# A change to a kernel

A Trainium2 kernel in raw Bass. Each change is traced through the code before it is run; then its result is given, and at the end why.

## The inputs

From the reference program:

~~~python
kernel_name = 'mk_vit_tower_cls_d1_tok_img1024_r4_28602a'
~~~

The reference program's inputs, by name, type and shape:

~~~text
x: float32 [8, 512, 256, 4]
cls_tok: float32 [1, 1, 256]
L0_tok_weight: float32 [256, 4]
L0_tok_weighted_sum: float32 [256, 256]
L0_attn_WQ: float32 [256, 256]
L0_attn_WK: float32 [256, 256]
L0_attn_WV: float32 [256, 256]
L0_attn_WO: float32 [256, 256]
L0_ffn_router_w: float32 [256, 8]
L0_ffn_router_b: float32 [8]
L0_ffn_w1: float32 [8, 256, 64]
L0_ffn_w2: float32 [8, 64, 1024]
L0_ffn_lin2_w: float32 [1024, 256]
L0_ffn_lin2_b: float32 [256]
~~~

## The kernel

This version passes the check below. Parts that the changes do not touch are left out, as marked.

~~~python
from contextlib import ExitStack
import concourse.bass as bass
from concourse import mybir
ALU = mybir.AluOpType
ACT = mybir.ActivationFunctionType
AX_X = mybir.AxisListType.X
F32 = mybir.dt.float32
BF16 = mybir.dt.bfloat16
P = 128
B, S, IN, DD = 8, 512, 256, 4
D, NH, DK = 256, 16, 16
NE, RK, F = 8, 64, 1024
NT = S // P
KX = IN * DD // P
HT = D // P
NC = NE * RK // P
NF = F // P
# ... lines 18 to 22 left out
STACK = DK * len(Q_PART)
MAX_UNITS = [(qt, h, n) for qt, n in ((0, 4), (1, 2), (2, 1), (3, 1)) for h in range(0, NH, n)]
EXP_UNITS = [[(j, 1) for j in range(4)], [(j, 1) for j in range(4)], [(0, 2), (2, 2)], [(0, 4)]]
N_EXP = 4 * sum(len(u) for u in EXP_UNITS)
S_CLS, S_MAX, S_MT, S_EXP = 0, 1, 1 + len(MAX_UNITS), 2 + len(MAX_UNITS)
S_USES = S_EXP + N_EXP
MAX_FROM = 1
SLOTS = 3
# ... lines 31 to 62 stand in the diff
BODY_USES = len(BODY_ORDER)
assert BODY_USES % SLOTS == 0 and S_USES % SLOTS == 0
OFFSET = {"pro": {u: n for n, u in enumerate(PRO_ORDER)},
          "body": {u: n + len(PRO_ORDER) for n, u in enumerate(BODY_ORDER)},
          "last": {u: n + len(PRO_ORDER) for n, u in enumerate(LAST_ORDER)},
# ... lines 68 to 72 left out
def first(b):
    return isinstance(b, int) and b == 0
# ... lines 75 to 83 left out
class Steps:
    def __init__(self, eng, sem):
        self.eng, self.sem, self.base, self.n = eng, sem, 0, 0
    def __call__(self, ins):
        self.n += 1
        ins.then_inc(self.sem, 1)
# ... lines 90 to 96 left out
def build(nc, x, cls_tok, weight, wsum, WQ, WK, WV, WO, rw, rb, w1, w2, lw, lb, out):
    ctx = ExitStack()
    with ctx:
        def sb(name, shape, dt=F32):
            return ctx.enter_context(nc.sbuf_tensor(name, shape, dt))
        def sem(name):
            return ctx.enter_context(nc.semaphore(name))
        bank = [ctx.enter_context(nc.psum_tensor(f"bank{i}", [P, 512], F32)) for i in range(8)]
        scratch = nc.dram_tensor("qk_parts", (3, 4 * P, S), BF16, kind="Internal").ap()
        ident = sb("ident", [P, P])
# ... lines 107 to 116 left out
        wtok = sb("wtok", [P, KX, D])
        wq = sb("wq", [P, HT, 2 * D])
        wv = sb("wv", [P, HT, D])
        wo = sb("wo", [P, HT, D])
        rw_sb = sb("rw_sb", [P, HT, NE])
        rb_sb = sb("rb_sb", [P, NE])
        w1_sb = sb("w1_sb", [P, HT, NE * RK])
# ... lines 124 to 130 left out
        xT = sb("xT", [P, 4, 4 * P])
        hn = sb("hn", [P, NT, D])
        hc = sb("hc", [P, NT, D])
        x1 = sb("x1", [P, NT, D])
        x1b = sb("x1b", [P, NT, D])
        z = sb("z", [P, NT, D])
        zT = sb("zT", [P, HT, S])
        aT = sb("aT", [P, HT, S])
        stats = sb("stats", [P, NT, 6])
# ... lines 140 to 143 left out
        parts = sb("parts", [P, 3, 4, S], BF16)
        qs = sb("qs", [P, NH, S], BF16)
        ks = sb("ks", [P, NH, S], BF16)
        va = sb("va", [P, NT, NH, 2 * DK])
# ... lines 148 to 151 left out
        mT = sb("mT", [P, S], BF16)
        pcls = sb("pcls", [P, NT, NH])
        ocls = sb("ocls", [P, NT, NH, DK + 1])
        pt = sb("pt", [P, 2, 4, S])
        ot = sb("ot", [P, 2, S])
# ... lines 157 to 162 stand in the diff
        cmp1 = sb("cmp1", [P, NT, NE, NE])
        cmp2 = sb("cmp2", [P, NT, NE, NE])
        rank = sb("rank", [P, NT, NE])
        mw = sb("mw", [P, NT, NE])
        tm = sb("tm", [P, 2, NE * RK])
        tT = sb("tT", [P, NC, S])
        g = sb("g", [P, 3, S])
# ... lines 170 to 173 left out
        rest = tm
# ... lines 175 to 187 left out
        z_ready = sem("z_ready")
        first_ready, second_ready, third_ready = sem("first_ready"), sem("second_ready"), sem("third_ready")
# ... lines 190 to 207 left out
        def written(eng, part, name, b):
            ps, full, free, k = d_at(part, name, b)
            eng.wait_ge(full, k + 1)
            return ps, free
        def taken(eng, part, name, b):
            ps, full, free, k = d_at(part, name, b)
            eng.wait_ge(free, k + 1)
# ... lines 215 to 218 left out
        def score_taken(eng, n, b):
            ps, full, free, k = s_at(n, b)
            eng.wait_ge(free, k + 1)
        block = ctx.enter_context(nc.Block())
        @block.sync
        def _(sp):
# ... lines 225 to 230 left out
            def stack(b):
                wait(sp, scr_r, 2 * len(Q_PART) * 16 * b)
                for p, ready in enumerate((first_ready, second_ready, third_ready)):
                    sp.wait_ge(ready, 4 * b + 4)
                    sp.dma_start(scratch[p].rearrange("(a r) t -> r a t", r=P), parts[:, p, :, :]).then_inc(scr_w, 16)
# ... lines 236 to 249 left out
            sp.dma_start(hc[:, 0, :], cls_tok[0].broadcast_to([P, D])).then_inc(cls_in, 16)
            load_x(0, 0)
            load_x(0, 1)
            sp.dma_start(wq[:, :, 0:D], WQ.rearrange("(k p) n -> p k n", p=P)).then_inc(attn_w, 16)
            sp.dma_start(wq[:, :, D:2 * D], WK.rearrange("(k p) n -> p k n", p=P)).then_inc(attn_w, 16)
            sp.dma_start(wv[:, :, :], WV.rearrange("(k p) n -> p k n", p=P)).then_inc(attn_w, 16)
            sp.dma_start(wo[:, :, :], WO.rearrange("(k p) n -> p k n", p=P)).then_inc(attn_w, 16)
            sp.dma_start(rw_sb[:, :, :], rw.rearrange("(k p) n -> p k n", p=P)).then_inc(ffn_in, 16)
            sp.dma_start(rb_sb[:, :], rb.rearrange("(a n) -> a n", a=1).broadcast_to([P, NE])).then_inc(ffn_in, 16)
            for k in range(HT):
                sp.dma_start(w1_sb[:, k, :].rearrange("p (e r) -> p e r", r=RK),
                             w1[:, k * P:(k + 1) * P, :].rearrange("e p r -> p e r")).then_inc(ffn_in, 16)
            sp.dma_start(bias[:, :], lb.rearrange("(a n) -> a n", a=1).broadcast_to([P, D])).then_inc(last_bias, 16)
# ... lines 263 to 287 left out
        def _(pool):
# ... lines 289 to 327 left out
            def third_parts(b, tiles):
                for j in tiles:
                    pool.wait_ge(second_ready, 4 * b + j + 1)
                    if j == 0:
                        wait(pool, scr_w, 48 * b)
                    G.tensor_tensor(parts[:, 2, j, :], rest[:, j % 2, :], parts[:, 1, j, :], ALU.subtract).then_inc(third_ready, 1)
            def cls_values(b):
                pool.wait_ge(pcls_ready, b + 1)
                if first(b):
                    pool.wait_ge(vcls_ready, 2)
                wait(pool, num_ready, 4 * b)
                G.tensor_tensor(ocls[:, :, :, :],
                                pcls[:, :, :].rearrange("p t (h a) -> p t h a", a=1).broadcast_to([P, NT, NH, DK + 1]),
# ... lines 341 to 347 stand in the diff
                G.tensor_tensor(x1b[:, 0:tiles, :], x1[:, 0:tiles, :],
                                bias[:, :].rearrange("p (a d) -> p a d", a=1).broadcast_to([P, tiles, D]),
                                ALU.add).then_inc(x1b_ready, 1)
            rsqrt(0, 1)
            rsqrt(1, NT)
# ... lines 353 to 370 left out
        def _(act):
            A = nc.scalar
            def copy(part, name, b, dst, src):
                ps, free = written(act, part, name, b)
                A.activation(dst, src(ps), ACT.Copy).then_inc(free, 1)
            def first_part(part, b, nb, i):
                if i == 0:
                    wait(act, scr_w, 48 * nb)
                ps, free = written(act, part, ("qk", i), b)
# ... lines 380 to 413 stand in the diff
                        wait(act, lin_full, b)
                    else:
                        act.wait_ge(g_used, (NF - 1) * b + f - 2)
                    ps, free = written(act, part, ("w2", f), b)
                    A.activation(g[:, f % 3, 0:n], ps[:, 0:n], ACT.Gelu).then_inc(free, 1)
            def exps(b, c):
# ... lines 420 to 423 left out
                    wait(act, pv_used, (CHUNKS - 4) * b + (NT - 1) * q + kt + 1)
                n = S - P * (c % NT)
                for u, j, w in units_of(c):
                    ps, free = scored(act, u, b)
                    A.activation(pt[:, c % 2, j:j + w, 0:n], ps[:, 0:w * n].rearrange("p (h n) -> p h n", h=w),
# ... lines 429 to 435 stand in the diff
                gelus(part, b, n)
                act.wait_ge(cs_ready, b + 1)
                wait(act, ocls_ready, b)
                A.activation(pcls[:, :, :], cs[:, :, :], ACT.Exp, scale=DK ** -0.5).then_inc(pcls_ready, 1)
# ... lines 440 to 457 left out
        def _(dve):
            V = nc.vector
            step = Steps(dve, dve_step)
            def layer_norm(n, src, tiles, meanwhile=None):
                even, odd = stats[:, 0:tiles, 0:3], stats[:, 0:tiles, 3:6]
                mean, dif, var = mv[:, 0, 0:tiles], mv[:, 1, 0:tiles], mv[:, 2, 0:tiles]
                V.tensor_tensor(mean, even[:, :, 1], odd[:, :, 1], ALU.add)
                V.tensor_tensor(dif, even[:, :, 1], odd[:, :, 1], ALU.subtract)
                step(V.tensor_tensor(var, even[:, :, 2], odd[:, :, 2], ALU.add))
                V.tensor_scalar(mean, mean, 0.5, None, ALU.mult)
                V.tensor_scalar(var, var, 1.0 / D, EPS, ALU.mult, ALU.add)
                step(V.scalar_tensor_tensor(out=dif, in0=dif, scalar=0.25, in1=dif, op0=ALU.mult, op1=ALU.mult))
                V.tensor_tensor(veps[:, 0:tiles], var, dif, ALU.add).then_inc(var_ready, 1)
                if meanwhile:
                    meanwhile()
                dve.wait_ge(rstd_ready, n + 1)
                for t in range(tiles):
                    ins = V.tensor_scalar(z[:, t, :], src[:, t, :], mv[:, 0, t:t + 1], rstd[:, t:t + 1], ALU.subtract, ALU.mult)
                ins.then_inc(z_ready, 1)
            def copy(part, name, b, dst, src):
                ps, free = written(dve, part, name, b)
                V.tensor_copy(dst, src(ps)).then_inc(free, 1)
            def take_x(part, b, t, half):
                copy(part, ("xt", t, half), b, xT[:, 2 * (t % 2) + half, :], lambda ps: ps[:, :])
            def take_h(part, b, t):
                if part != "pro" and t == 0:
                    dve.wait_ge(hc_ready, b + 1)
                copy(part, ("tok", t), b, hn[:, t, :], lambda ps: ps[:, 0:D])
                taken(dve, part, ("tok", t), b)
                step(V.bn_stats(stats[:, t, :], hn[:, t, :]))
            def split(part, b, nb, j):
                dve.wait_ge(first_ready, 4 * nb + j + 1)
# ... lines 490 to 497 stand in the diff
            def normalise(part, b, q):
                if q == 0:
                    dve.wait_ge(ocls_ready, b + 1)
                ps, free = written(dve, part, ("bt", q), b)
                group = ps[:, :].rearrange("p (t h d) -> p t h d", t=NT, h=4)
                wait(dve, at_ready, 4 * b + q)
                V.tensor_tensor(num[:, :, :, :], group[:, :, :, 0:DK + 1], ocls[:, :, 4 * q:4 * q + 4, :], ALU.add).then_inc(free, 1)
                taken(dve, part, ("bt", q), b)
                V.reciprocal(rden[:, :, :], num[:, :, :, DK]).then_inc(num_ready, 1)
                dve.wait_ge(num_ready, 4 * b + q + 1)
                o = at[:, :, 4 * DK * q:4 * DK * (q + 1)].rearrange("p t (h d) -> p t h d", h=4)
                r = rden[:, :, :].rearrange("p t (h a) -> p t h a", a=1).broadcast_to([P, NT, 4, DK])
                V.tensor_tensor(o, num[:, :, :, 0:DK], r, ALU.mult).then_inc(at_ready, 1)
            def router(part, b, j, tiles):
                ps, free = written(dve, part, ("rt",), b)
                logits = ps[:, 0:tiles * NE].rearrange("p (t e) -> p t e", e=NE)
                own_lg = lg[:, 0:tiles, :]
                def over_experts(a):
                    return a[:, 0:tiles].rearrange("p (t a) -> p t a", a=1).broadcast_to([P, tiles, NE])
                bias_lg = rb_sb[:, :].rearrange("p (a e) -> p a e", a=1).broadcast_to([P, tiles, NE])
                if first(j):
                    dve.wait_ge(ffn_in, 64)
                step(V.tensor_tensor(own_lg, logits, bias_lg, ALU.add))
                step(V.tensor_reduce(lmax[:, 0:tiles], own_lg, AX_X, ALU.max))
                V.tensor_tensor(own_lg, own_lg, over_experts(lmax), ALU.subtract).then_inc(free, 1)
# ... lines 523 to 533 left out
                step(V.tensor_tensor(eq, eq, low, ALU.mult))
                step(V.tensor_tensor(gt, gt, eq, ALU.add))
                step(V.tensor_reduce(rank[:, 0:tiles, :], gt, AX_X, ALU.add))
                step(V.scalar_tensor_tensor(out=mw[:, 0:tiles, :], in0=rank[:, 0:tiles, :], scalar=2.0,
# ... lines 538 to 563 stand in the diff
                if new:
                    dve.wait_ge(third_ready, 4 * j + 4)
                router(part, b, j, tiles)
                for t in range(tiles):
                    if t >= 2:
                        written(dve, part, ("tt", t - 2), b)
                    ps, free = written(dve, part, ("w1", t), b)
                    V.tensor_tensor(tm[:, t % 2, :].rearrange("p (e r) -> p e r", r=RK), ps[:, :].rearrange("p (e r) -> p e r", r=RK),
                                    mw[:, t, :].rearrange("p (e a) -> p e a", a=1).broadcast_to([P, NE, RK]), ALU.mult).then_inc(free, 1)
            def finish(b, tiles):
                dve.wait_ge(lin_full, b + 1)
                dve.wait_ge(x1b_ready, b + 1)
                for t in range(tiles):
                    V.tensor_tensor(x1b[:, t, :], bank[3 + t // 2][:, D * (t % 2):D * (t % 2 + 1)], x1b[:, t, :], ALU.add).then_inc(out_ready, 1)
            def maxima(b):
                ps, free = scored(dve, S_CLS, b)
                wait(dve, pcls_ready, b)
                V.tensor_copy(cs[:, :, :], ps[:, 0:NT * NH].rearrange("p (t h) -> p t h", h=NH)).then_inc(free, 1)
                for i, (qt, h, w) in enumerate(MAX_UNITS):
                    n = P * (qt + 1)
                    ps, free = scored(dve, S_MAX + i, b)
                    V.tensor_reduce(top[:, qt, h:h + w], ps[:, 0:w * n].rearrange("p (h n) -> p h n", h=w), AX_X, ALU.max).then_inc(free, 1)
# ... lines 586 to 594 left out
            def max_rows(b):
                ps, free = scored(dve, S_MT, b)
                V.tensor_copy(mT[STACK:P, :], ps[STACK:P, :]).then_inc(free, 1)
                score_taken(dve, S_MT, b)
                for q in range(4):
                    V.tensor_copy(qs[STACK:P, 4 * q:4 * q + 4, :],
                                  mT[STACK:P, :].rearrange("p (a t) -> p a t", a=1).broadcast_to([P - STACK, 4, S])).then_inc(qs_max, 1)
            def turn(part, b, tiles, new=True):
                maxima(b)
                max_rows(b)
# ... lines 605 to 623 stand in the diff
            dve.wait_ge(cls_in, 16)
            step(V.bn_stats(stats[:, 0, :], hc[:, 0, :]))
            layer_norm(0, hc, 1)
            V.memset(va[:, :, :, DK:DK + 1], 1.0)
            V.memset(va[:, :, :, DK + 1:2 * DK], 0.0).then_inc(va_set, 1)
            V.memset(vcls[:, :, DK:DK + 1], 1.0).then_inc(vcls_ready, 1)
            V.tensor_copy(ks[STACK:P, :, :], select[STACK:P, :].rearrange("p (h a) -> p h a", a=1).broadcast_to([P - STACK, NH, S])).then_inc(stack_set, 1)
            taken(dve, "pro", ("wrep",), 0)
            for k in range(KX):
                ps, free = written(dve, "pro", ("wtok", k), 0)
                V.tensor_tensor(wtok[:, k, :], ps[:, 0:D], wrep, ALU.mult).then_inc(free, 1)
            taken(dve, "pro", ("ck",), 0)
            for ht in range(HT):
                ins = V.tensor_scalar(kblk[:, ht, :], headmask[:, ht, :], kc[:, ht:ht + 1], None, ALU.mult)
            ins.then_inc(kblk_ready, 1)
            taken(dve, "pro", ("cv",), 0)
            V.tensor_copy(at[:, 0, :].rearrange("p (h d) -> p h d", d=DK), vcls[:, :, 0:DK]).then_inc(vcls_ready, 1)
            for t in range(NT):
                take_x("pro", 0, t, 0)
# ... lines 643 to 648 stand in the diff
            per = step.n - before
            with dve.Fori(1, B - 1) as b:
                step.loop(b - 1, per)
                turn("body", b, NT)
# ... lines 653 to 656 left out
        def _(pe):
            T = nc.tensor
            def d_bank(part, name, b):
                ps, full, free, k = d_at(part, name, b)
                wait(pe, free, k)
                return ps, full
            def s_bank(n, b):
                ps, full, free, k = s_at(n, b)
                wait(pe, free, k)
                return ps, full
            def transpose_tiles(part, name, b, src, tiles):
                for ht in range(HT):
                    ps, full = d_bank(part, (name, ht), b)
                    for t in range(tiles):
                        ins = T.transpose(ps[:, t * P:(t + 1) * P], src[:, t, ht * P:(ht + 1) * P], ident[:, :])
                    ins.then_inc(full, 1)
            def xt(part, b, t, half):
                nb = 0 if part == "pro" else b + 1
                if half == 0:
                    pe.wait_ge(x_full[t % 2], 32 * nb + 16 * (t // 2) + 16)
                ps, full = d_bank(part, ("xt", t, half), b)
# ... lines 678 to 699 stand in the diff
                pe.wait_ge(ot_ready, 4 * b + q + 1)
                ps, full = d_bank(part, ("bt", q), b)
                for t in range(NT):
                    ins = T.transpose(ps[:, t * P:(t + 1) * P], ot[:, q % 2, t * P:(t + 1) * P], ident[:, :])
                ins.then_inc(full, 1)
# ... lines 705 to 712 stand in the diff
                for c in range(NC):
# ... lines 714 to 770 stand in the diff
                        taken(pe, tail_of(b)[0], ("tt", t), tail_of(b)[1])
                    if first(b):
                        pe.wait_ge(ffn_w, 32)
                ps, full = d_bank(part, ("w2", f), b)
                for c in range(NC):
                    ins = T.matmul(ps[:, 0:n], w2_sb[:, c, f * P:(f + 1) * P], tT[:, c, 0:n], start=(c == 0), stop=(c == NC - 1),
                                   skip_group_check=True)
                    if c < NC - 1:
                        between()
                ins.then_inc(full, 1)
                between()
            def ffn_out(part, b, f, n, between=lambda: None):
                taken(pe, part, ("w2", f), b)
                if f == 0:
                    wait(pe, ot_ready, 4 * b)
                for t in range(n // P):
                    ins = T.matmul(bank[3 + t // 2][:, D * (t % 2):D * (t % 2 + 1)], g[:, f % 3, t * P:(t + 1) * P], lw_sb[:, f, :],
                                   start=(f == 0 and t % 2 == 0), stop=(f == NF - 1), skip_group_check=True)
                    if t < n // P - 1:
                        between()
                ins.then_inc(g_used if f < NF - 1 else lin_full, 1)
                between()
            def cls_scores(b):
                ps, full = s_bank(S_CLS, b)
                part, turn_ = brought_up(b)
# ... lines 796 to 806 stand in the diff
                ps, full = s_bank(S_MAX + i, b)
                if i == 0:
                    pe.wait_ge(scr_r, 2 * len(Q_PART) * 16 * (b + 1))
                for j in range(w):
                    T.matmul(ps[:, j * n:(j + 1) * n], qs[0:STACK, h0 + j, qt * P:(qt + 1) * P], ks[0:STACK, h0 + j, 0:n],
                             start=True, stop=False, skip_group_check=True)
                    ins = T.matmul(ps[:, (j + 1) * n - P:(j + 1) * n], identb[:, :], maskq[:, :],
                                   start=False, stop=True, skip_group_check=True)
                ins.then_inc(full, 1)
            def turn_maxima(b):
                pe.wait_ge(mhl_ready, b + 1)
                ps, full = s_bank(S_MT, b)
                for t in range(NT):
                    ins = T.matmul(ps[STACK:P, t * P:(t + 1) * P], mhl[:, t, :], identb[:, :], start=True, stop=True)
                ins.then_inc(full, 1)
            def exp_unit(b, c, u, j, w):
                kt, n = c % NT, S - P * (c % NT)
                ps, full = s_bank(u, b)
                for i in range(w):
# ... lines 826 to 828 left out
                    ins = T.matmul(ps[:, i * n:i * n + P], identb[:, :], maskk[:, :], start=False, stop=True, skip_group_check=True)
                ins.then_inc(full, 1)
            def values(b, c):
                q, kt = c // NT, c % NT
                n = S - P * kt
                for u, _, _ in units_of(c):
                    score_taken(pe, u, b)
                if kt == 0:
                    if q < 2:
                        pe.wait_ge(out_ready, 4 * b + 1)
                    else:
                        pe.wait_ge(ot_ready, 4 * b + q - 1)
                for j in range(4):
# ... lines 842 to 898 stand in the diff
                tail(part, b, new, NT)
            pe.wait_ge(consts, CONSTS)
            pe.wait_ge(identb_ready, 1)
            pe.wait_ge(tok_w, 32)
            for i in range(HT):
                ps, full = d_bank("pro", ("ws", i), 0)
                for a in range(HT):
                    ins = T.transpose(ps[:, a * P:(a + 1) * P], ws_sb[:, a, i * P:(i + 1) * P], ident[:, :])
                ins.then_inc(full, 1)
            ps, full = d_bank("pro", ("wt",), 0)
            for a in range(HT):
                ins = T.transpose(ps[0:DD, a * P:(a + 1) * P], w_sb[:, a, :], ident[:, :])
            ins.then_inc(full, 1)
            taken(pe, "pro", ("wt",), 0)
            ps, full = d_bank("pro", ("wrep",), 0)
            T.matmul(ps[:, 0:D], spread4[:, :], wT[:, :], start=True, stop=True).then_inc(full, 1)
            both("pro", "ws", 0)
            for k in range(KX):
                ps, full = d_bank("pro", ("wtok", k), 0)
                T.matmul(ps[:, 0:D], spread[:, k % 4, :], wsT[:, k // 4, :], start=True, stop=True).then_inc(full, 1)
            pe.wait_ge(z_ready, 1)
            transpose_tiles("pro", "czt", 0, z, 1)
# ... lines 921 to 923 left out
            for ht in range(HT):
                for k in range(HT):
                    ins = T.matmul(ps[:, ht * P:(ht + 1) * P], wq[:, k, D + ht * P:D + (ht + 1) * P], zT[:, k, 0:P],
                                   start=(k == 0), stop=(k == HT - 1))
            ins.then_inc(full, 1)
            project("pro", ("cv",), 0, lambda k: zT[:, k, 0:P], lambda k: wv[:, k, :], D)
            for i in range(KX):
                taken(pe, "pro", ("wtok", i), 0)
# ... lines 932 to 939 stand in the diff
            with pe.Fori(1, B - 1) as b:
                turn("body", b, S)
            turn("last", B - 1, S, False)
            for f in range(NF):
                ffn_mid("end", B, f, S)
                if f:
                    ffn_out("end", B, f - 1, S)
# ... lines 947 to 949 left out
def kernel(**inputs):
# ... lines 951 to 955 left out
    for name in INPUTS:
# ... lines 957 to 960 left out
        args.append(nc.dram_tensor("in_" + name, a.shape, mybir.dt.from_np(a.dtype), kind="ExternalInput").ap())
    args.append(nc.dram_tensor("out_h", (B, S + 1, D), F32, kind="ExternalOutput").ap())
# ... lines 963 to 965 left out
~~~

## The check

Each version is built for the chip and then run in the instruction-level simulator with its race detector on. The run must end, and the outputs must be finite and agree with the reference within bounds. A version can fail by a data race, a semaphore race, a deadlock, NaN or inf, wrong values, a read of memory that it has not written, or a refusal by the build. The simulator fills memory that was never written with NaN and refuses most reads of bytes that still belong to an earlier tile.

## Change 1, to the kernel above

~~~diff
--- before.py
+++ after.py
@@ -31,32 +31,32 @@
 CONSTS = 20
 def tok_uses(t):
     return [("xt", t, 0), ("xt", t, 1), ("tok", t)]
+UP_USES = [("zt1", 0), ("zt1", 1), ("qk", 0)]
 def tail_uses(new, tiles):
     def filler(*uses):
         return list(uses) if new else []
-    out = filler(("zt1", 0), ("zt1", 1), ("qk", 0))
-    out += [("bt", 3)] if tiles == NT else []
-    out += filler(("qk", 1)) + [("att", 0), ("att", 1)] + filler(("qk", 2))
-    out += [("wo", t) for t in range(tiles)]
-    out += filler(("qk", 3), ("v", 0), ("v", 1)) + [("zt2", 0), ("zt2", 1)] + filler(("v", 2)) + [("rt",)]
+    out = filler(("qk", 1)) + ([("bt", 3)] if tiles == NT else [])
+    out += filler(("qk", 2)) + [("att", 0), ("att", 1)] + filler(("qk", 3))
+    out += [("wo", t) for t in range(0, tiles, 2)]
+    out += filler(("v", 0)) + [("zt2", 0), ("zt2", 1)] + filler(("v", 2)) + [("lt",)]
     if tiles < NT:
-        return out + [("w1", 0), ("tt", 0)] + filler(("v", 3))
-    return out + [("w1", 0), ("w1", 1), ("w1", 2), ("tt", 0), ("w1", 3), ("tt", 1), ("tt", 2)] + filler(("v", 3)) + [("tt", 3)]
+        return out + [("w1", 0), ("rt",), ("tt", 0)]
+    return out + [("w1", 0), ("rt",), ("w1", 1), ("w1", 2), ("tt", 0), ("w1", 3), ("tt", 1), ("tt", 2), ("tt", 3)]
 def attention_uses(new):
-    out = [("xt", 0, 0), ("xt", 0, 1)] if new else []
+    out = tok_uses(0) + tok_uses(1)[0:2] if new else []
     for q in range(4):
-        if new:
-            out.append(("tok", q))
+        if new and q + 1 < NT:
+            out.append(("tok", q + 1))
         if q:
             out.append(("bt", q - 1))
-        if new and q + 1 < NT:
-            out += [("xt", q + 1, 0), ("xt", q + 1, 1)]
-    return out
+        if new and q + 2 < NT:
+            out += tok_uses(q + 2)[0:2]
+    return out + (UP_USES if new else [])
 W2_USES = [("w2", f) for f in range(NF)]
 PRO_ORDER = (
     [("ws", 0), ("ws", 1), ("wt",), ("wrep",)] + [("wtok", k) for k in range(KX)]
     + [("czt", 0), ("czt", 1), ("ck",), ("cv",)]
-    + [u for t in range(NT) for u in tok_uses(t)] + tail_uses(True, 1)
+    + [u for t in range(NT) for u in tok_uses(t)] + UP_USES + tail_uses(True, 1)
 )
 BODY_ORDER = W2_USES + attention_uses(True) + tail_uses(True, NT)
 LAST_ORDER = W2_USES + attention_uses(False) + tail_uses(False, NT)
@@ -157,6 +157,7 @@
         num = sb("num", [P, NT, 4, DK + 1])
         rden = sb("rden", [P, NT, 4])
         at = sb("at", [P, NT, D])
+        lgT = sb("lgT", [NE, S])
         lg = sb("lg", [P, NT, NE])
         lmax = sb("lmax", [P, NT])
         lsum = sb("lsum", [P, NT])
@@ -341,7 +342,7 @@
                                 vcls[:, :, :].rearrange("p (a h) d -> p a h d", a=1).broadcast_to([P, NT, NH, DK + 1]),
                                 ALU.mult).then_inc(ocls_ready, 1)
             def add_bias(part, b, j, tiles):
-                taken(pool, part, ("wo", tiles - 1), b)
+                taken(pool, part, ("wo", 2 * ((tiles - 1) // 2)), b)
                 wait(pool, out_stored, 16 * j)
                 if first(j):
                     pool.wait_ge(last_bias, 16)
@@ -380,34 +381,36 @@
                 if i < HT:
                     A.activation(qT[:, i, :], ps[:, :], ACT.Copy)
                 A.activation(parts[:, 0, i, :], ps[:, :], ACT.Copy).then_inc(first_ready, 1)
-            def v_tile(part, b, t):
-                copy(part, ("v", t), b, va[:, t, :, 0:DK], lambda ps: ps[:, 0:D].rearrange("p (h d) -> p h d", d=DK))
+            def second_part(part, b, i):
+                taken(act, part, ("qk", i), b)
+                A.activation(parts[:, 1, i, :], rest[:, i % 2, :], ACT.Copy).then_inc(second_ready, 1)
+            def v_tiles(part, b, t):
+                copy(part, ("v", t), b, va[:, t:t + 2, :, 0:DK], lambda ps: ps[:, :].rearrange("p (t h d) -> p t h d", t=2, d=DK))
             def tT_tile(part, b, t):
                 copy(part, ("tt", t), b, tT[:, :, t * P:(t + 1) * P], lambda ps: ps[:, :].rearrange("p (c n) -> p c n", c=NC))
             def tail(part, b, nb, new, tiles):
                 if new:
-                    copy(part, ("zt1", 0), b, zT[:, 0, :], lambda ps: ps[:, :])
                     first_part(part, b, nb, 0)
                     first_part(part, b, nb, 1)
+                    second_part(part, b, 0)
+                    first_part(part, b, nb, 2)
+                    second_part(part, b, 1)
                 copy(part, ("att", 0), b, aT[:, 0, 0:tiles * P], lambda ps: ps[:, 0:tiles * P])
                 if new:
-                    first_part(part, b, nb, 2)
+                    second_part(part, b, 2)
                     first_part(part, b, nb, 3)
                     if part == "pro":
                         act.wait_ge(va_set, 1)
-                    v_tile(part, b, 0)
-                    v_tile(part, b, 1)
+                    v_tiles(part, b, 0)
                 copy(part, ("zt2", 0), b, aT[:, 0, 0:tiles * P], lambda ps: ps[:, 0:tiles * P])
                 if new:
-                    v_tile(part, b, 2)
+                    second_part(part, b, 3)
+                    v_tiles(part, b, 2)
+                copy(part, ("lt",), b, lgT[:, 0:tiles * P], lambda ps: ps[0:NE, 0:tiles * P])
                 taken(act, part, ("rt",), b)
                 A.activation(lg[:, 0:tiles, :], lg[:, 0:tiles, :], ACT.Exp).then_inc(lexp, 1)
-                for t in range(min(tiles, NT - 1)):
+                for t in range(tiles):
                     tT_tile(part, b, t)
-                if new:
-                    v_tile(part, b, 3)
-                if tiles == NT:
-                    tT_tile(part, b, NT - 1)
             def gelus(part, b, n):
                 for f in range(NF):
                     if f < 3:
@@ -429,7 +432,7 @@
                                  ACT.Exp, scale=DK ** -0.5).then_inc(free, 1)
             def copy_h(b):
                 part, turn_ = tail_of(b)
-                taken(act, part, ("wo", 0 if first(b) else NT - 1), turn_)
+                taken(act, part, ("wo", 0 if first(b) else NT - 2), turn_)
                 A.activation(hc[:, :, :], hn[:, :, :], ACT.Copy).then_inc(hc_ready, 1)
             def turn(part, b, n, new=True):
                 copy_h(b)
@@ -490,8 +493,9 @@
                 wait(dve, third_ready, 4 * nb + j - 1)
                 ps, free = written(dve, part, ("qk", j), b)
                 V.tensor_tensor(rest[:, j % 2, :], ps[:, :], parts[:, 0, j, :], ALU.subtract).then_inc(free, 1)
-                taken(dve, part, ("qk", j), b)
-                V.tensor_copy(parts[:, 1, j, :], rest[:, j % 2, :]).then_inc(second_ready, 1)
+            def take_z(part, b):
+                copy(part, ("zt1", 0), b, zT[:, 0, :], lambda ps: ps[:, :])
+                copy(part, ("zt1", 1), b, zT[:, 1, :], lambda ps: ps[:, :])
             def take_group(b, q):
                 dve.wait_ge(pv_full, 4 * b + q + 1)
                 V.tensor_copy(ot[:, q % 2, :], bank[3 + q % 2][:, :]).then_inc(ot_ready, 1)
@@ -538,26 +542,28 @@
                                             in1=own_lg, op0=ALU.is_lt, op1=ALU.mult))
             def tail(part, b, j, new, tiles):
                 if new:
-                    copy(part, ("zt1", 1), b, zT[:, 1, :], lambda ps: ps[:, :])
+                    split(part, b, j, 0)
                 if tiles == NT:
                     take_group(b, 3)
                 if new:
-                    split(part, b, j, 0)
+                    split(part, b, j, 1)
                 if tiles == NT:
                     normalise(part, b, 3)
-                if new:
-                    split(part, b, j, 1)
                 copy(part, ("att", 1), b, aT[:, 1, 0:tiles * P], lambda ps: ps[:, 0:tiles * P])
                 if new:
                     split(part, b, j, 2)
-                for t in range(tiles):
+                for t in range(0, tiles, 2):
+                    w = min(2, tiles)
                     if part != "pro" and t == 0:
                         dve.wait_ge(hc_ready, b + 1)
                         dve.wait_ge(x1b_ready, b + 1)
                     ps, free = written(dve, part, ("wo", t), b)
-                    V.tensor_tensor(x1[:, t, :], ps[:, 0:D], hc[:, t, :], ALU.add).then_inc(free, 1)
+                    V.tensor_tensor(x1[:, t:t + w, :], ps[:, 0:w * D].rearrange("p (t d) -> p t d", t=w), hc[:, t:t + w, :],
+                                    ALU.add).then_inc(free, 1)
                     taken(dve, part, ("wo", t), b)
-                    step(V.bn_stats(stats[:, t, :], x1[:, t, :]))
+                    for i in range(t, t + w):
+                        ins = V.bn_stats(stats[:, i, :], x1[:, i, :])
+                    step(ins)
                 n = {"pro": 2, "last": 2 * B + 1}[part] if part != "body" else 2 * b + 4
                 layer_norm(n, x1, tiles, (lambda: split(part, b, j, 3)) if new else None)
                 copy(part, ("zt2", 1), b, aT[:, 1, 0:tiles * P], lambda ps: ps[:, 0:tiles * P])
@@ -605,19 +611,24 @@
                 if new:
                     take_x(part, b, 0, 0)
                     take_x(part, b, 0, 1)
+                    take_h(part, b, 0)
+                    take_x(part, b, 1, 0)
+                    take_x(part, b, 1, 1)
                 finish(b, tiles)
                 for q in range(4):
                     if q:
                         take_group(b, q - 1)
-                    if new:
-                        take_h(part, b, q)
+                    if new and q + 1 < NT:
+                        take_h(part, b, q + 1)
+                    if new and q + 2 == NT:
+                        layer_norm(2 * b + 3, hn, NT)
                     if q:
                         normalise(part, b, q - 1)
-                    if new and q + 1 < NT:
-                        take_x(part, b, q + 1, 0)
-                        take_x(part, b, q + 1, 1)
-                if new:
-                    layer_norm(2 * b + 3, hn, NT)
+                    if new and q + 2 < NT:
+                        take_x(part, b, q + 2, 0)
+                        take_x(part, b, q + 2, 1)
+                if new:
+                    take_z(part, b)
                 tail(part, b, b + 1, new, NT)
             dve.wait_ge(consts, CONSTS)
             V.tensor_copy(identb[:, :], ident[:, :]).then_inc(identb_ready, 1)
@@ -643,6 +654,7 @@
                 take_x("pro", 0, t, 1)
                 take_h("pro", 0, t)
             layer_norm(1, hn, NT)
+            take_z("pro", 0)
             tail("pro", 0, 0, True, 1)
             before = step.n
             turn("body", 0, 1)
@@ -678,22 +690,36 @@
                 for k in range(4):
                     ins = T.transpose(ps[:, k * P:(k + 1) * P], xin[:, t % 2, (4 * half + k) * P:(4 * half + k + 1) * P], ident[:, :])
                 ins.then_inc(full, 1)
-            def tok(part, b, t, half):
-                taken(pe, part, ("xt", t, half), b)
-                if half == 0:
+            def tok(part, b, t, quarter):
+                if quarter % 2 == 0:
+                    taken(pe, part, ("xt", t, quarter // 2), b)
+                if quarter == 0:
                     ps, full = d_bank(part, ("tok", t), b)
                 else:
                     ps, full, _, _ = d_at(part, ("tok", t), b)
-                for k in range(4):
-                    ins = T.matmul(ps[:, 0:D], xT[:, 2 * (t % 2) + half, k * P:(k + 1) * P], wtok[:, 4 * half + k, :],
-                                   start=(half == 0 and k == 0), stop=(half == 1 and k == 3), skip_group_check=True)
-                if half == 1:
+                for k in (2 * quarter, 2 * quarter + 1):
+                    ins = T.matmul(ps[:, 0:D], xT[:, 2 * (t % 2) + k // 4, (k % 4) * P:(k % 4 + 1) * P], wtok[:, k, :],
+                                   start=(k == 0), stop=(k == KX - 1), skip_group_check=True)
+                if quarter == 3:
                     ins.then_inc(full, 1)
             def project(part, name, b, lhs, rhs, width):
                 ps, full = d_bank(part, name, b)
                 for k in range(HT):
                     ins = T.matmul(ps[:, 0:width], lhs(k), rhs(k), start=(k == 0), stop=(k == HT - 1))
                 ins.then_inc(full, 1)
+            def bring_up(part, b):
+                def zt1(ht):
+                    ps, full = d_bank(part, ("zt1", ht), b)
+                    for t in range(NT):
+                        ins = T.transpose(ps[:, t * P:(t + 1) * P], z[:, t, ht * P:(ht + 1) * P], ident[:, :])
+                    ins.then_inc(full, 1)
+                def qk0():
+                    both(part, "zt1", b)
+                    qk_tile(part, b, 0)
+                def after_norm():
+                    pe.wait_ge(z_ready, 2 if part == "pro" else 2 * b + 4)
+                    zt1(0)
+                return [after_norm, lambda: zt1(1), qk0]
             def qk_tile(part, b, j):
                 project(part, ("qk", j), b, lambda k: wq[:, k, j * P:(j + 1) * P], lambda k: zT[:, k, :], S)
             def back(part, b, q):
@@ -705,8 +731,15 @@
             def both(part, name, b):
                 taken(pe, part, (name, 0), b)
                 taken(pe, part, (name, 1), b)
-            def v_tile(part, b, t):
-                project(part, ("v", t), b, lambda k: zT[:, k, t * P:(t + 1) * P], lambda k: wv[:, k, :], D)
+            def pair(part, name, b, t0, tiles, src, w):
+                ps, full = d_bank(part, (name, t0), b)
+                for t in range(t0, min(t0 + 2, tiles)):
+                    for k in range(HT):
+                        ins = T.matmul(ps[:, D * (t - t0):D * (t - t0 + 1)], src[:, k, t * P:(t + 1) * P], w[:, k, :],
+                                       start=(k == 0), stop=(k == HT - 1))
+                ins.then_inc(full, 1)
+            def w1_tile(part, b, t):
+                project(part, ("w1", t), b, lambda k: aT[:, k, t * P:(t + 1) * P], lambda k: w1_sb[:, k, :], NE * RK)
             def weighted(part, b, t):
                 taken(pe, part, ("w1", t), b)
                 ps, full = d_bank(part, ("tt", t), b)
@@ -714,57 +747,51 @@
                     ins = T.transpose(ps[:, c * P:(c + 1) * P], tm[:, t % 2, c * P:(c + 1) * P], ident[:, :])
                 ins.then_inc(full, 1)
             def tail(part, b, new, tiles):
-                if new:
-                    pe.wait_ge(z_ready, 2 if part == "pro" else 2 * b + 4)
-                    transpose_tiles(part, "zt1", b, z, NT)
                 if tiles == NT:
                     values(b, CHUNKS - 1)
                 if new:
-                    both(part, "zt1", b)
-                    qk_tile(part, b, 0)
+                    qk_tile(part, b, 1)
                 if tiles == NT:
                     back(part, b, 3)
                 if new:
-                    qk_tile(part, b, 1)
+                    qk_tile(part, b, 2)
                 if tiles == NT:
                     pe.wait_ge(at_ready, 4 * b + 4)
                 else:
                     pe.wait_ge(vcls_ready, 2)
                 transpose_tiles(part, "att", b, at, tiles)
                 if new:
-                    qk_tile(part, b, 2)
+                    qk_tile(part, b, 3)
                 both(part, "att", b)
-                for t in range(tiles):
-                    project(part, ("wo", t), b, lambda k: aT[:, k, t * P:(t + 1) * P], lambda k: wo[:, k, :], D)
-                if new:
-                    qk_tile(part, b, 3)
-                    v_tile(part, b, 0)
-                    v_tile(part, b, 1)
+                for t in range(0, tiles, 2):
+                    pair(part, "wo", b, t, tiles, aT, wo)
+                if new:
+                    pair(part, "v", b, 0, NT, zT, wv)
                 pe.wait_ge(z_ready, 2 * b + 5 if part == "body" else {"pro": 3, "last": 2 * B + 2}[part])
                 transpose_tiles(part, "zt2", b, z, tiles)
                 if new:
-                    v_tile(part, b, 2)
+                    pair(part, "v", b, 2, NT, zT, wv)
                 both(part, "zt2", b)
                 if part == "pro":
                     pe.wait_ge(ffn_in, 64)
+                ps, full = d_bank(part, ("lt",), b)
+                for k in range(HT):
+                    ins = T.matmul(ps[0:NE, 0:tiles * P], rw_sb[:, k, :], aT[:, k, 0:tiles * P], start=(k == 0), stop=(k == HT - 1))
+                ins.then_inc(full, 1)
+                w1_tile(part, b, 0)
+                taken(pe, part, ("lt",), b)
                 ps, full = d_bank(part, ("rt",), b)
                 for t in range(tiles):
-                    o = ps[:, t * NE:(t + 1) * NE]
-                    for k in range(HT):
-                        ins = T.matmul(o, aT[:, k, t * P:(t + 1) * P], rw_sb[:, k, :], start=(k == 0), stop=(k == HT - 1))
-                ins.then_inc(full, 1)
-                for t in range(min(tiles, NT - 1)):
-                    project(part, ("w1", t), b, lambda k: aT[:, k, t * P:(t + 1) * P], lambda k: w1_sb[:, k, :], NE * RK)
+                    ins = T.transpose(ps[:, t * NE:(t + 1) * NE], lgT[:, t * P:(t + 1) * P], ident[0:NE, 0:NE])
+                ins.then_inc(full, 1)
+                if tiles == NT:
+                    w1_tile(part, b, 1)
+                    w1_tile(part, b, 2)
                 weighted(part, b, 0)
                 if tiles == NT:
-                    t = NT - 1
-                    project(part, ("w1", t), b, lambda k: aT[:, k, t * P:(t + 1) * P], lambda k: w1_sb[:, k, :], NE * RK)
-                    weighted(part, b, 1)
-                    weighted(part, b, 2)
-                if new:
-                    v_tile(part, b, 3)
-                if tiles == NT:
-                    weighted(part, b, 3)
+                    w1_tile(part, b, 3)
+                    for t in range(1, NT):
+                        weighted(part, b, t)
             def ffn_mid(part, b, f, n, between=lambda: None):
                 if f == 0:
                     for t in range(n // P):
@@ -796,11 +823,13 @@
                 taken(pe, part, ("qk", 1), turn_)
                 if first(b):
                     pe.wait_ge(kblk_ready, 1)
-                for qt in range(NT):
+                def tile(qt):
                     for ht in range(HT):
                         ins = T.matmul(ps[:, qt * NH:(qt + 1) * NH], qT[:, ht, qt * P:(qt + 1) * P], kblk[:, ht, :],
-                                       start=(ht == 0), stop=(ht == HT - 1))
-                ins.then_inc(full, 1)
+                                       start=(ht == 0), stop=(ht == HT - 1), skip_group_check=True)
+                    if qt == NT - 1:
+                        ins.then_inc(full, 1)
+                return iter([lambda qt=qt: tile(qt) for qt in range(NT)])
             def max_unit(b, i):
                 qt, h0, w = MAX_UNITS[i]
                 n = P * (qt + 1)
@@ -842,57 +871,52 @@
                     ins = T.matmul(bank[3 + q % 2][32 * j:32 * j + 32, P * kt:S], va[:, kt, 4 * q + j, :], pt[:, c % 2, j, 0:n],
                                    start=(kt == 0), stop=(kt == NT - 1), skip_group_check=True)
                 ins.then_inc(pv_full if kt == NT - 1 else pv_used, 1)
+            def nothing():
+                pass
             def attend_group(part, b, q, new):
                 c = NT * q
                 pe.wait_ge(qs_max, 4 * b + q + 1)
                 units = [[lambda c=c, u=u: exp_unit(b, c, *u) for u in units_of(c)] for c in range(c, c + NT)]
-                units[0][0]()
-                units[0][1]()
-                if q:
-                    values(b, c - 1)
-                if new:
-                    tok(part, b, q, 0)
-                units[0][2]()
-                if new:
-                    tok(part, b, q, 1)
-                units[0][3]()
-                units[1][0]()
-                values(b, c)
-                units[1][1]()
-                if q:
-                    back(part, b, q - 1)
-                units[1][2]()
-                if new and q + 1 < NT:
-                    xt(part, b, q + 1, 0)
-                units[1][3]()
-                units[2][0]()
-                values(b, c + 1)
-                if new and q + 1 < NT:
-                    xt(part, b, q + 1, 1)
-                units[2][1]()
-                units[3][0]()
-                values(b, c + 2)
+                tok_step = [lambda i=i: tok(part, b, q + 1, i) for i in range(4)] if new and q + 1 < NT else [nothing] * 4
+                back_step = (lambda: back(part, b, q - 1)) if q else nothing
+                before = (lambda: values(b, c - 1)) if q else nothing
+                x_step = [lambda i=i: xt(part, b, q + 2, i) for i in range(2)] if new and q + 2 < NT else [nothing] * 2
+                up = bring_up(part, b) if new and q + 1 == NT else [nothing] * 3
+                for item in (
+                        units[0][0], tok_step[0], units[0][1], before, units[0][2], tok_step[1], units[0][3], tok_step[2],
+                        units[1][0], lambda: values(b, c), units[1][1], tok_step[3], units[1][2], back_step, up[0],
+                        units[1][3], x_step[0], up[1], units[2][0], lambda: values(b, c + 1), units[2][1], x_step[1], up[2],
+                        units[3][0], lambda: values(b, c + 2)):
+                    item()
             def turn(part, b, n, new=True):
                 units = iter(range(len(MAX_UNITS)))
+                cls_tiles = cls_scores(b)
                 def one_unit():
                     for i in units:
                         max_unit(b, i)
                         break
+                def one_cls_tile():
+                    for tile in cls_tiles:
+                        tile()
+                        break
                 for f in range(NF - 1):
-                    between = one_unit if f >= MAX_FROM else lambda: None
-                    if f == MAX_FROM:
-                        cls_scores(b)
+                    between = one_unit if f >= MAX_FROM else one_cls_tile
                     ffn_mid(part, b, f, n, between)
                     if f:
                         ffn_out(part, b, f - 1, n, between)
                 for i in units:
                     max_unit(b, i)
                 ffn_mid(part, b, NF - 1, n)
-                ffn_out(part, b, NF - 2, n)
-                turn_maxima(b)
                 if new:
                     xt(part, b, 0, 0)
                     xt(part, b, 0, 1)
+                turn_maxima(b)
+                ffn_out(part, b, NF - 2, n)
+                if new:
+                    for i in range(4):
+                        tok(part, b, 0, i)
+                    xt(part, b, 1, 0)
+                    xt(part, b, 1, 1)
                 ffn_out(part, b, NF - 1, n)
                 for q in range(4):
                     attend_group(part, b, q, new)
@@ -932,8 +956,10 @@
             for t in range(NT):
                 for half in range(2):
                     xt("pro", 0, t, half)
-                for half in range(2):
-                    tok("pro", 0, t, half)
+                for i in range(4):
+                    tok("pro", 0, t, i)
+                for stage in bring_up("pro", 0):
+                    stage()
             tail("pro", 0, True, 1)
             pe.wait_ge(stack_set, 1)
             turn("body", 0, P)
~~~

### Trace

1. Hunks in order.
 - Use tables: `UP_USES` is new, `wo` and `v` become pairs, `lt` is added, and `attention_uses` is shifted one token tile ahead. These index the rotating `SLOTS = 3` PSUM slots.
 - `lgT` [NE, S] F32 is added in SBUF.
 - `add_bias` and `copy_h` move their `taken` to the last `wo` pair.
 - Scalar engine: `second_part` now writes `parts[:, 1]` and increments `second_ready`. `v_tiles` copies two tiles. `lt` is copied to `lgT`.
 - Vector engine: `split` loses its second copy, `take_z` copies both `zt1` halves, `wo` is added in pairs, and the token takes move ahead.
 - Vector prologue: `take_z("pro", 0)` follows `layer_norm(1, hn, NT)`.
 - Tensor engine: `tok` runs in quarters, `bring_up` and `pair` are new, and the router goes through `lt` and a transpose.
 - `cls_scores` becomes an iterator, and `attend_group` and `turn` are rescheduled.
 - Tensor prologue: `tok` is called for four quarters and `bring_up("pro", 0)` is called.

2. Does the body still use a multiple of three slots? `W2_USES` has 8. `attention_uses(True)` gives 5, then 3 for q=0, 4 for q=1, 2 for q=2, 1 for q=3, and 3 from `UP_USES`: 18. `tail_uses(True, NT)` gives qk1, bt3, qk2, att x2, qk3 (6), wo x2 (2), v0, zt2 x2, v2, lt (5), and 9 from w1 0 on: 22. The total is 48, divisible by 3. `S_USES` is 46 + 44 = 90, also divisible. The assertion holds.

3. Does the tensor engine's issue order match the tables in the body? `turn` issues w2 7, then xt 0, tok 0, xt 1, as `tok_uses(0) + tok_uses(1)[0:2]`. Group q issues `tok_step[0]` (which takes the bank of tok q+1), then `back_step` (bt q-1), then `x_step` (xt q+2): the table's order. For q=3 it is `back_step`, then `up[0]`, `up[1]`, `up[2]`: bt 2, zt1 0, zt1 1, qk 0. The tail goes qk1, bt3, qk2, att, qk3, wo, v0, zt2, v2, lt, w1 0, rt. The orders agree.

4. Are the new operands legal?
 - `ps[0:NE, 0:tiles * P]` is at most 512 fp32 columns, one bank.
 - `lgT[:, t*P:(t+1)*P]` with `ident[0:NE, 0:NE]` transposes 8 partitions into 128 by 8.
 - The paired `x1` add has one PSUM input and one SBUF input, within the one-PSUM-input rule for VectorE in the Trainium skill's PSUM page.
 - `lgT` is written by the `lt` copy before `taken(pe, part, ("lt",), b)` lets the transposes read it. `lgT` adds 2048 bytes per partition, small growth.
 - `pair` puts two start=True groups in one bank. The second group's start clears bits only after the first group has finished both k steps, so the first sum keeps its data.

5. `second_part` reads `rest[:, i % 2, :]` after `taken(act, part, ("qk", i), b)`, which waits on the `free` increment of the subtraction in `split`. `third_parts` waits on `second_ready` 4b + j + 1, still one increment per i. For `rest` reuse, `split` j=2 waits `third_ready` >= 4*nb + 1, so `third_parts` j=0 is done, and it had itself waited for `second_ready`. Closed.

6. The tensor prologue, by its indentation:
 `for t in range(NT):` / `xt("pro", 0, t, half)` / `tok("pro", 0, t, i)` / `for stage in bring_up("pro", 0): stage()`, then `tail("pro", 0, True, 1)` one level out. The `for stage` line stands at the same depth as `for i in range(4):`, so it is in the body of the t loop. Is `bring_up` then run at t=0, before tokens 1 to 3? Yes: the trip t=0 issues xt(0,0), xt(0,1), four quarters of tok 0, then `after_norm`.

7. What does that first call wait on? `pe.wait_ge(z_ready, 2 if part == "pro" else 2 * b + 4)`: value 2. The increments of `z_ready` come from `layer_norm`, one per call. `layer_norm(0, hc, 1)` brings it to 1, which the tensor engine already used at `pe.wait_ge(z_ready, 1)`. The second is `layer_norm(1, hn, NT)`, placed after the vector engine's loop over t of `take_x("pro", 0, t, 0)`, `take_x("pro", 0, t, 1)`, `take_h("pro", 0, t)`.

8. Can the vector engine reach it? Trip t=0 finishes: the xt tiles and tok 0 are issued before the wait. At t=1, `take_x("pro", 0, 1, 0)` calls `written(dve, "pro", ("xt", 1, 0), 0)`, which waits for the `full` increment attached to the last transpose of xt(1,0). The tensor engine issues that only in its trip t=1, after the wait of step 7. The tensor engine waits for `z_ready` = 2, and the vector engine waits for a `full` increment behind that wait in the same instruction stream.

9. Could another engine supply either value? The transposes into the xt bank are issued only by `xt` on the tensor engine. The printed code has no `z_ready` increment outside `layer_norm`, and the vector engine's later calls lie behind the same blocked wait. Scalar and Pool work cannot release it: `rsqrt(1, NT)` itself needs `var_ready` from `layer_norm(1)`. The full count of `xt` is a counted wait, so earlier uses of that bank do not satisfy it, k being the use's own position. The cycle is closed on every schedule.

10. Could a different fault come first? Before the stall only the ws, wt, wrep, wtok, czt, ck, cv, xt 0 and tok 0 uses run. Their code is unchanged except `tok` by quarters: quarter 0 waits for xT half 0, quarter 2 for half 1, with k=0 start and k=7 stop, so slices k // 4 and k % 4 read the proper tiles. `PRO_ORDER` indexes these uses as before, since `UP_USES` comes after all tokens. Nothing there races.

11. Weighing: the body's rescheduling traces clean where printed. The prologue call inside the t loop is certain, comes first, and leaves the tensor and vector engines waiting on each other at t=0. The forecast is a deadlock in the prologue, with the tensor engine stuck at `z_ready` >= 2 and the vector engine at xt(1,0).

Verdict before the run: it deadlocks (chance of passing: 2 in 100).

### Result

The version deadlocked.

~~~text
DeadlockException: Deadlock detected!
simulate(): machine quiescent with 25 timeline(s) still parked — deadlock:
  core 0 I-1106: parked on SemWait { wait: SyncWait { sync_type: semaphore, id: 107, ant_name: Some("d_full1"), wait_mode: sem_ge_imm, wait_value: Some(7), wait_reg: None }, receive_overhead_ns: 7 }
  core 0 I-2249: parked on SemWait { wait: SyncWait { sync_type: semaphore, id: 130, ant_name: Some("z_ready"), wait_mode: sem_ge_imm, wait_value: Some(2), wait_reg: None }, receive_overhead_ns: 12 }
  core 0 I-278: parked on SemWait { wait: SyncWait { sync_type: semaphore, id: 128, ant_name: Some("var_ready"), wait_mode: sem_ge_imm, wait_value: Some(2), wait_reg: None }, receive_overhead_ns: 35 }
[cut]
~~~

## Trying a fix

Steps 6 to 9 found it. `z_ready` parked at 2 is the first `bring_up` inside the token loop; `var_ready` parked at 2 is `rsqrt(1, NT)`; `d_full1` at 7 is likely `take_x`'s wait for xt(1,0). The cut list leaves the rest unseen. The call must follow the loop.

~~~diff
--- before.py
+++ after.py
@@ -959,6 +959,6 @@
                 for i in range(4):
                     tok("pro", 0, t, i)
-                for stage in bring_up("pro", 0):
-                    stage()
+            for stage in bring_up("pro", 0):
+                stage()
             tail("pro", 0, True, 1)
             pe.wait_ge(stack_set, 1)
~~~

With the loop over `bring_up` one level out, all four token tiles are issued before the wait for `z_ready` at 2, and `zt1` 0, `zt1` 1 and `qk` 0 are issued once, as `PRO_ORDER` lists them before the tail. The vector engine then reaches `layer_norm(1, hn, NT)` and `take_z("pro", 0)`. No wait value or space changes. The remaining risk is a race or wait in the rescheduled body, which the stall hid and whose left-out lines cannot be checked. Chance of passing: 87 in 100.

The patched version passed the check.

The run confirms that dedenting the `bring_up` call cures the deadlock: the wait at 2 now follows all four tiles, the prologue ends and the rescheduled body passes. The patch was not run on a chip. It adds no order that the change had not intended and gives up no part of it. The tries guessed only that `d_full1` at 7 is xt(1,0), and marked it likely. No printed line repeats the slip.

## Why change 1 failed

The deciding rule comes from the code: each engine runs its own stream in order, and neither wait has another supplier. Before the change, the wait for `z_ready` 2 stood in `tail`, called after the t loop, so every tile had been issued. A chip would hang too: the Trainium skill's page on debugging hangs lists unsatisfiable semaphore waits as a cause.

The trace in hindsight. The forecast was right, by the real cause. Steps 6 to 8 decided it. Recounts hold: 48 body uses, 90 score uses, `third_ready` 4*nb + 1. Step 9 is false in "k being the use's own position": xt(1,0) has position 16 + 3 = 19 in `PRO_ORDER`. With three slots taken in turn (the body of `d_at` is left out), that is slot 1, k = 6, and a wait of 7; the argument survives. Its clause that transposes into the xt bank come only from `xt` is too wide, since all uses rotate through the same slots; it holds for the transposes of the xt tiles, and no other use can stand in for xt(1,0) in the count. Step 9 also rested on left-out lines for `rsqrt`'s wait, and the parked `var_ready` 2 supports it. The failing run stopped before step 4's 8-partition transpose and step 3's rescheduled body. The patched version keeps both unchanged and passes, which bears them out in the simulator.

To carry over. When a stage with a semaphore wait is added beside a loop, read its indentation and check that the awaited increment does not need a later trip of that loop on the waiting engine.
